# A change to a kernel

A Trainium2 kernel in raw Bass. Each change is traced through the code before it is run; then its result is given, and at the end why.

## The inputs

From the reference program:

~~~python
kernel_name = 'mk_gnn_resnorm_d1_gnn_r64_bde240'
_drawn_inputs = setup_inputs
def setup_inputs(seed: int=0):
    np.random.seed(seed)
    _w = jnp.asarray
    def _rec_inputs():
        import jax
        import jax.numpy as jnp
        _gk = jax.random.key(seed)
        x = -0.0005121 + 1.001 * jax.random.normal(jax.random.fold_in(_gk, 1), (100000, 64), jnp.float32)
        src = jax.random.randint(jax.random.fold_in(_gk, 2), (50000,), 0, 100000, jnp.int32)
        dst = jax.random.randint(jax.random.fold_in(_gk, 3), (50000,), 0, 100000, jnp.int32)
        _o = jnp.argsort(dst, stable=True)
        src = src[_o]
        dst = dst[_o]
        edge_attr_64 = -9.77346e-05 + 0.999888 * jax.random.normal(jax.random.fold_in(_gk, 12), (50000, 64), jnp.float32)
        return (x, src, dst, edge_attr_64)
    x, src, dst, edge_attr_64 = _rec_inputs()
    def _L0_gnn_setup():
        import jax, jax.numpy as jnp
        import numpy as np
        N_NODES = 50000
        N_EDGES = 12500
        D = 64
        H = 128
        key = jax.random.key(seed)
        ks = jax.random.split(key, 8)
        s = 0.05
        return {'nodes': jax.random.normal(ks[0], (N_NODES, D), jnp.float32), 'edges': jax.random.normal(ks[1], (N_EDGES, D), jnp.float32), 'We1': jax.random.normal(ks[2], (3 * D, H), jnp.float32) * s, 'be1': jnp.zeros((H,), jnp.float32), 'We2': jax.random.normal(ks[3], (H, D), jnp.float32) * s, 'be2': jnp.zeros((D,), jnp.float32), 'Wn1': jax.random.normal(ks[4], (2 * D, H), jnp.float32) * s, 'bn1': jnp.zeros((H,), jnp.float32), 'Wn2': jax.random.normal(ks[5], (H, D), jnp.float32) * s, 'bn2': jnp.zeros((D,), jnp.float32), 'senders': jax.random.randint(ks[6], (N_EDGES,), 0, N_NODES, jnp.int32), 'receivers': jax.random.randint(ks[7], (N_EDGES,), 0, N_NODES, jnp.int32)}
    _L0_gnn_all = _L0_gnn_setup()
    _L0_gnn_in = {k: v for k, v in _L0_gnn_all.items() if k in ('We1', 'be1', 'We2', 'be2', 'Wn1', 'bn1', 'Wn2', 'bn2')}
    del _L0_gnn_all
    return {'x': x, 'src': src, 'dst': dst, 'edge_attr_64': edge_attr_64, 'L0_gnn_We1': _L0_gnn_in['We1'], 'L0_gnn_be1': _L0_gnn_in['be1'], 'L0_gnn_We2': _L0_gnn_in['We2'], 'L0_gnn_be2': _L0_gnn_in['be2'], 'L0_gnn_Wn1': _L0_gnn_in['Wn1'], 'L0_gnn_bn1': _L0_gnn_in['bn1'], 'L0_gnn_Wn2': _L0_gnn_in['Wn2'], 'L0_gnn_bn2': _L0_gnn_in['bn2']}
def setup_inputs(seed=0):
    import zlib
    import numpy as np
    out = dict(_drawn_inputs(seed))
    spreads = {'L0_gnn_be1': (0.0, 0.8),
     'L0_gnn_be2': (0.0, 0.646),
     'L0_gnn_bn1': (0.0, 0.1),
     'L0_gnn_bn2': (0.0, 0.1)}
    factors = {'edge_attr_64': 3.648}
    for name, (base, spread) in spreads.items():
        noise = np.random.default_rng([zlib.crc32(name.encode()), seed]).standard_normal(out[name].shape)
        drawn = base * np.exp(spread * noise) if base else spread * noise
        out[name] = jnp.asarray(drawn.astype(out[name].dtype))
    for name, factor in factors.items():
        out[name] = (out[name] * factor).astype(out[name].dtype)
    return out
~~~

## The kernel

This version passes the check below. Parts that the changes do not touch are left out, as marked.

~~~python
from contextlib import ExitStack
import concourse.bass as bass
from concourse import mybir
P = 128
F32 = mybir.dt.float32
F32R = mybir.dt.float32r
BF16 = mybir.dt.bfloat16
F16 = mybir.dt.float16
AX_X = mybir.AxisListType.X
I32 = mybir.dt.int32
ALU = mybir.AluOpType
ACT = mybir.ActivationFunctionType
U = 4
GROUP = U * P
EPS = 1e-5
def gnn_resnorm(nc, x, src, dst, edges, we1, be1, we2, be2, wn1, bn1, wn2, bn2, out):
    N, D = x.shape
    E = src.shape[0]
    H = we1.shape[1]
    REC = H + 2
    EG = -(-E // GROUP)
    ETAIL = (E - (EG - 1) * GROUP) // U
    NG = -(-N // GROUP)
# ... lines 24 to 26 left out
    EPAIRS, NPAIRS = EG // 2, NG // 2
    ODD = 64
    IDS = ODD + EPAIRS
    SPAN = 3
    XWIN = SPAN * P
    assert EPAIRS <= ODD and U * IDS <= 512 and N >= XWIN
# ... lines 33 to 35 left out
    HALF = 2 * GROUP
    BLOCKS = HALF // P
    LAG = 4
    KNOWN_GROUPS = LAG - 2
# ... lines 40 to 45 left out
    assert HIGHS <= PLAN and ROWB <= PLAN and EROWS * ECOLS == E and N <= PLAN * PLAN * P and NPAIRS == EG and E + P <= EG * GROUP
    starts = nc.dram_tensor("starts", [PLAN, PLAN], I32, kind="Internal").ap()
    messages = nc.dram_tensor("messages", [EG * GROUP, REC], F32, kind="Internal").ap()
    bases = nc.dram_tensor("bases", [EPAIRS, U], I32, kind="Internal").ap()
    rels = nc.dram_tensor("rels", [EPAIRS, GROUP], F16, kind="Internal").ap()
# ... lines 51 to 58 left out
    with ExitStack() as ctx:
# ... lines 60 to 66 left out
        ident = sb("ident", [P, P])
        earlier = sb("earlier", [P, P])
        spare = sb("spare", [P, 1])
        before = sb("before", [PLAN, PLAN])
# ... lines 71 to 103 left out
        we2_sb = sb("we2_sb", [P, D])
        we2_t = sb("we2_t", [D, P])
        we2n = sb("we2n", [P, H])
        be2_c = sb("be2_c", [D, 1])
        be2n_b = sb("be2n_b", [P, H])
        wn1_a = sb("wn1_a", [D, H])
# ... lines 110 to 121 left out
        bases_row = sb("bases_row", [1, EPAIRS * U], I32)
# ... lines 123 to 146 left out
        windows = sb("windows", [P, 2, BLOCKS, REC])
        place = sb("place", [P, P])
        place_i = sb("place_i", [P, P], I32)
        half_base = sb("half_base", [P, BLOCKS])
        half_base_i = sb("half_base_i", [P, BLOCKS], I32)
        in_block = sb("in_block", [P, 2, BLOCKS])
        onehot = sb("onehot", [P, 2, BLOCKS, P])
# ... lines 154 to 176 left out
        ps_we2_t, ps_we2n, ps_be2n = ps_eh[0:D, 0:P], ps_eh[:, P:2 * P], ps_eh[:, 2 * P:3 * P]
        ps_faults = ps_new[0:1, 0:1]
        s_weights = sem("s_weights")
# ... lines 180 to 211 left out
        placed = sem("placed")
        base_moved = sem("base_moved")
        we2_turned = sem("we2_turned")
        we2_copied = sem("we2_copied")
        we2_joined = sem("we2_joined")
        we2_ready = sem("we2_ready")
        onehot_made = sem("onehot_made")
# ... lines 219 to 225 left out
        ids_laid = sem("ids_laid")
# ... lines 227 to 277 left out
        NWEIGHTS = 17
# ... lines 279 to 304 left out
        LAST = (NPAIRS + 1 + LAG) // 2
        def fast_pairs(eng, step, ahead=0, behind=0):
            for i in range(UNROLLED + behind):
                step(i)
            with eng.Fori(UNROLLED + behind, EPAIRS - 1 - ahead) as i:
                step(i)
            for i in range(EPAIRS - 1 - ahead, LAST + 1):
                step(i)
        def has_edges(i):
            return not isinstance(i, int) or i < EPAIRS
        def has_half(i, s, off=0):
            return not isinstance(i, int) or 0 <= 2 * i + s - LAG + off < NPAIRS
        def half_is(i, s, h):
            return isinstance(i, int) and 2 * i + s - LAG == h
        def is_last(h):
            return isinstance(h, int) and h == NPAIRS - 1
        def rows_of_half(t, h):
            return t[bass.ds(h * HALF, HALF), :].rearrange("(w p u) d -> p w (u d)", w=2, u=U)
        def load_x_of_half(eng, h, slot):
            for w in range(2):
                n = NTAIL if w == 1 and is_last(h) else P
                eng.dma_start(xt[0:n, slot, :, w, :],
                              x[bass.ds(h * HALF + w * GROUP, n * U), :].rearrange("(p u) d -> p u d", u=U))\
                   .then_inc(x_in[slot], 16)
        def load_rows_of_half(eng, t, h, tile, slot, s_done):
            if is_last(h):
                for w, n in ((0, P), (1, NTAIL)):
                    eng.dma_start(tile[0:n, 2 * slot + w, :], rows(t, 2 * h + w, n, D)).then_inc(s_done, 16)
            else:
                eng.dma_start(tile[:, 2 * slot:2 * slot + 2, :], rows_of_half(t, h)).then_inc(s_done, 16)
        def tile_rows(t, g):
            return t[bass.ds(g * GROUP, GROUP), :].rearrange("(u p) d -> p u d", u=U)
        def last_tile_rows(t):
            first = (EG - 1) * GROUP
            return (t[first:first + TFULL * P, :].rearrange("(u p) d -> p u d", p=P),
                    t[first + TFULL * P:E, :])
# ... lines 341 to 356 left out
        def _(sp):
# ... lines 358 to 362 left out
            for w, a in ((we1_er[:, :], we1[0:2 * D, :]), (we1_es[0:D, :], we1[0:D, :]),
                         (we1_es[D:2 * D, :], we1[2 * D:3 * D, :]), (we1_rr[0:D, :], we1[D:2 * D, :]),
                         (we1_rr[D:2 * D, :], we1[D:2 * D, :]), (we1_ss[0:D, :], we1[2 * D:3 * D, :]),
                         (we1_ss[D:2 * D, :], we1[2 * D:3 * D, :]), (we2_sb[:, :], we2), (wn1_a[:, :], wn1[0:D, :]),
# ... lines 367 to 369 left out
                         (be2_c[:, :], be2.rearrange("(d o) -> d o", o=1)),
                         (bn2_c[0:D, :], bn2.rearrange("(d o) -> d o", o=1)),
                         (bn2_c[D:2 * D, :], bn2.rearrange("(d o) -> d o", o=1))):
                sp.dma_start(w, a).then_inc(s_weights, 16)
# ... lines 374 to 392 left out
            def load_places(i):
                if not is_first(i):
                    sp.wait_ge(pick_made, i)
                sp.dma_start(rel_b[:, :], rels[bass.ds(i, 1), :].to_broadcast([P, GROUP])).then_inc(rel_in, 16)
# ... lines 397 to 409 left out
            def fast():
                def first_edges(h):
                    _, first = nc.values_load_multi_w_load_instructions(
                        starts_row[0:1, bass.ds(h * BLOCKS, BLOCKS)], engines=[mybir.EngineType.SP],
                        min_val=0, max_val=E, skip_runtime_bounds_check_because="they are counts of some of E edges")
                    return first
                def load_windows(h, first, slot, reused):
                    for w in range(2):
# ... lines 418 to 420 left out
                        for k in range(w * U, (w + 1) * U):
                            sp.dma_start(windows[:, slot, k, :], messages[bass.ds(first[k], BLOCK_EDGES), :])\
                              .then_inc(windows_in[slot], 16)
                def step(i):
                    for s in range(2):
                        h = 2 * i + s - LAG
                        load_next = has_half(i, s, 1)
                        if load_next:
                            first = first_edges(h + 1)
                        if not (isinstance(i, int) and not 0 < i <= EPAIRS):
                            sp.wait_ge(rec_out[s], 16 * i + 16 * (s == 1 and isinstance(i, int) and i == EPAIRS))
                            sp.sem_inc(sp_passed, 1)
                        if load_next:
                            load_windows(h + 1, first, 1 - s, not (half_is(i, s, -1) or half_is(i, s, 0)))
                        if has_edges(i + 1):
# ... lines 436 to 440 left out
            def general_path():
# ... lines 442 to 447 left out
                pairs(sp, 0, EPAIRS, store_recs)
                for s in range(2):
                    sp.wait_ge(rec_out[s], 16 * EPAIRS + 16 * s)
# ... lines 451 to 459 left out
                pairs(sp, 0, EPAIRS, load_rec)
# ... lines 461 to 471 left out
                with sp.Fori(0, NPAIRS // 2 - 2) as i:
                    for s in range(2):
                        load_nodes(i + 1, s)
                for s in range(2):
                    load_nodes(NPAIRS // 2 - 1, s)
            choose(sp, fast, general_path)
        @block.gpsimd
        def _(pool):
            pool.memset(ident[:, :], 0.0).then_inc(s_const, 1)
# ... lines 481 to 483 left out
            pool.iota(limit[:, :], pattern=[[GROUP, PLAN // BLOCKS], [0, BLOCKS]],
                      base=KNOWN_GROUPS * GROUP - BLOCK_EDGES, channel_multiplier=PLAN // BLOCKS * GROUP)\
                .then_inc(plan_iota, 1)
            pool.iota(place_i[:, :], pattern=[[1, U], [U, P // U]], base=0, channel_multiplier=0).then_inc(plan_iota, 1)
            pool.iota(half_base_i[:, :], pattern=[[P, BLOCKS]], base=0, channel_multiplier=0).then_inc(plan_iota, 1)
# ... lines 489 to 491 left out
            pool.affine_select(out=ident[:, :], in_=ident[:, :], compare_op=ALU.not_equal, fill=1.0,
# ... lines 493 to 496 left out
            pool.affine_select(out=before[:, :], in_=before[:, :], compare_op=ALU.is_gt, fill=0.0,
                               base=0, pattern=[[1, PLAN]], channel_multiplier=-1).then_inc(s_const2, 1)
            def gather_group(i, s, receivers):
                g = 2 * i + s
                pool.wait_ge(ids_staged, g + 1)
                if not is_first(i):
                    pool.wait_ge(e_turned, g - 1)
                pool.sem_inc(pool_passed, 1)
                for u in range(U):
                    if receivers:
                        pool.indirect_dma_start(
                            out=edge_recv[:, s, u, D:2 * D], out_offset=None, in_=x,
                            in_offset=bass.IndirectOffsetOnAxis(ap=gather_ids[:, s, 1, u:u + 1], axis=0))\
                            .then_inc(gathered[s], 16)
                        pool.indirect_dma_start(
                            out=sender[:, s, u * D:(u + 1) * D], out_offset=None, in_=x,
                            in_offset=bass.IndirectOffsetOnAxis(ap=gather_ids[:, s, 0, u:u + 1], axis=0))\
                            .then_inc(gathered[s], 16)
                    else:
                        pool.indirect_dma_start(
                            out=edge_recv[:, s, u, D:2 * D], out_offset=None, in_=x,
                            in_offset=bass.IndirectOffsetOnAxis(ap=gather_ids[:, s, 0, u:u + 1], axis=0))\
                            .then_inc(gathered[s], 16)
            gather_group(0, 0, True)
            gather_group(0, 1, False)
            gather_group(1, 0, True)
            def fast():
                gather_group(1, 1, False)
                def gather(i):
                    gather_group(i, 0, True)
# ... lines 527 to 532 stand in the diff
                gather_group(1, 1, True)
                def gather(i):
                    for s in range(2):
                        gather_group(i, s, True)
                with pool.Fori(2, EPAIRS) as i:
                    gather(i)
                pool.wait_ge(s_zeroed, 16 * ZPARTS)
                def scatter(i):
                    for s in range(2):
                        n = eparts(i, s)
                        for u in range(U):
                            k = U * (2 * i + s) + u
                            pool.wait_ge(row_made, k + 1)
                            pool.wait_ge(sum_copied, k + 1)
                            if not (is_first(i) and s == 0 and u == 0):
                                pool.wait_ge(scattered, 16 * k)
                            pool.sem_inc(pool_passed, 1)
                            pool.indirect_dma_start(
                                out=sums,
                                out_offset=bass.IndirectOffsetOnAxis(ap=row_id[0:n, u % 2:u % 2 + 1], axis=0),
                                in_=summed[0:n, u % 2, :], in_offset=None, compute_op=ALU.add)\
                                .then_inc(scattered, 16)
                pairs(pool, 0, EPAIRS, scatter)
            choose(pool, fast, general_path)
        @block.tensor
        def _(pe):
            def plan_count():
                pe.wait_ge(plan_onehots, 3)
                for k in range(ROWB):
                    mm = pe.matmul(ps_under, is_hi[:, k, :], under_lo[:, k, :], start=(k == 0), stop=(k == ROWB - 1))
                mm.then_inc(plan_counted, 1)
            def plan_sum():
                pe.wait_ge(plan_under, 1)
                pe.matmul(ps_starts, ident[0:PLAN, 0:PLAN], under[:, 0:PLAN], start=True, stop=False)
                pe.matmul(ps_starts, before[:, :], under[:, PLAN:PLAN + 1].to_broadcast([PLAN, PLAN]),
                          start=False, stop=True).then_inc(plan_summed, 1)
            def faults_sum():
                pe.wait_ge(faults_made, 3)
                for c in range(3):
                    mm = pe.matmul(ps_faults, faults[:, c:c + 1], ones[:, :], start=(c == 0), stop=(c == 2))
                mm.then_inc(faults_summed, 1)
            def stay_warm(bank, n):
                for k in range(n):
                    pe.matmul(bank[:, (k % U) * P:(k % U + 1) * P], ident[:, :], ident[:, :], start=True, stop=True)
            pe.wait_ge(s_const2, 3)
            stay_warm(ps_er, 36)
            plan_count()
            pe.wait_ge(ids_moved, 3)
            for e in range(2):
                for u in range(U):
                    t = pe.transpose(ps_ends[e][:, u * IDS:(u + 1) * IDS],
# ... lines 584 to 595 stand in the diff
                pe.wait_ge(edges_in[s], 16 * i + 16 + 16 * is_tail(i, s))
                pe.wait_ge(gathered[s], 2 * U * 16 * (i + 1) + U * 16 * s)
                if not (is_first(i) and s == 0):
                    pe.wait_ge(er_copied, g)
                    pe.wait_ge(s_copied, g)
                for u in range(U):
                    pe.transpose(ps_er[:, u * P:u * P + n], edge_recv[0:n, s, u, :], ident[0:n, 0:n])
# ... lines 603 to 608 stand in the diff
                pe.wait_ge(xlow_made, i + 1)
                pe.wait_ge(s_copied, g)
                pe.wait_ge(e_relu, g)
                for u in range(U):
                    for k in range(SPAN):
                        pe.matmul(ps_s[:, u * P:(u + 1) * P], xparts[:, u, k, :], pick[:, k, u * P:(u + 1) * P],
                                  start=(k == 0), stop=(k == SPAN - 1))
            def turn_senders(i):
                g = 2 * i + 1
                pe.wait_ge(edges_in[1], 16 * i + 16 + 16 * is_tail(i, 1))
                pe.wait_ge(gathered[1], U * 16 * (i + 1))
                pe.wait_ge(er_copied, g)
                for u in range(U):
                    t = pe.transpose(ps_er[:, u * P:(u + 1) * P], edge_recv[:, 1, u, :], ident[:, :])
                t.then_inc(e_turned, 1)
            def hide_picked(i):
                g = 2 * i + 1
                pe.wait_ge(er_copied, g + 1)
                pe.wait_ge(s_copied, g + 1)
                pe.wait_ge(e_relu, g)
                pe.matmul(ps_eh[:, :], we1_es[:, :], edge_recv_t[:, 1, :], start=True, stop=False)
                pe.matmul(ps_eh[:, :], we1_rr_hi[:, :], recv_t[:, :], start=False, stop=False)
                pe.matmul(ps_eh[:, :], we1_rr_lo[:, :], recv_t[:, :], start=False, stop=True)\
                  .then_inc(e_hidden, 1)
            def hide_edges(i, s):
                g = 2 * i + s
                n = P
                pe.wait_ge(er_copied, g + 1)
                pe.wait_ge(s_copied, g + 1)
                if not (is_first(i) and s == 0):
# ... lines 639 to 660 left out
            def turn_x(h, slot, first):
                if not first:
                    pe.wait_ge(node_copied, h)
                for u in range(U):
                    t = pe.transpose(ps_node[:, u * P:(u + 1) * P],
                                     xt[:, slot, u, :, :].rearrange("p w d -> p (w d)"), ident[:, :])
                t.then_inc(n_turned, 1)
            def hide_x(h, slot, first):
                pe.wait_ge(node_copied, h + 1)
                if not first:
                    pe.wait_ge(n_relu, 2 * h)
                for u in range(U):
                    for w in range(2):
                        pe.matmul(ps_nh2[w][:, u * P:(u + 1) * P], wn1_xx[w * D:(w + 1) * D, :],
                                  node_t[w * D:(w + 1) * D, slot, u * P:(u + 1) * P], start=(u == 0), stop=False)
            def new_nodes(h):
                pe.wait_ge(n_relu, 2 * h + 2)
                for u in range(U):
                    for w in range(2):
                        mm = pe.matmul(ps_msg[w * D:(w + 1) * D, u * P:(u + 1) * P], wn2_sb[:, :],
                                       nhid[:, w, u * P:(u + 1) * P], start=True, stop=True)
                mm.then_inc(n_new, 1)
            def turn_back(h, first):
                pe.wait_ge(n_summed, h + 1)
                if not first:
                    pe.wait_ge(n_centered, h)
                for u in range(U):
                    t = pe.transpose(ps_new[:, u * P:(u + 1) * P], sum_t[:, u * P:(u + 1) * P], ident[:, :])
                t.then_inc(n_back, 1)
            def edge_group(i, s):
# ... lines 691 to 697 stand in the diff
            message_edges(0, 0)
            def fast():
                def add_messages(h, slot, w):
                    for b in range(U):
                        mm = pe.matmul(ps_nh2[w][:, :].rearrange("p (u b r) -> p b u r", u=U, b=U)[:, b, :, :],
                                       windows[:, slot, U * w + b, 0:H],
                                       onehot[:, slot, U * w + b, :].rearrange("p (u r) -> p u r", u=U),
                                       start=False, stop=(b == U - 1))
                    mm.then_inc(n_hidden, 1)
                def turned_ahead(i, s):
                    return isinstance(i, int) and 1 < 2 * i + s <= LAG
                def turn_group(i, s):
                    if s == 0:
                        turn_edges(i, s)
                        return
                    if is_first(i):
                        pe.wait_ge(rr_low, 1)
                    pick_receivers(i)
                    turn_senders(i)
                def step(i):
                    for s in range(2):
                        h = 2 * i + s - LAG
                        first = half_is(i, s, 0)
                        edges_too, nodes_too = has_edges(i), has_half(i, s)
                        if is_first(i) and s == 0:
                            continue
                        if edges_too and not turned_ahead(i, s):
                            turn_group(i, s)
# ... lines 726 to 732 stand in the diff
                        elif edges_too:
                            hide_picked(i)
                        if nodes_too:
                            hide_x(h, s, first)
                        if has_half(i, s, -1):
                            pe.wait_ge(rec_made, 2 * i + s if edges_too else EG)
                            new_nodes(h - 1)
                        if nodes_too:
# ... lines 741 to 746 stand in the diff
                            turn_group(i + s, 1 - s)
                        if edges_too:
                            if has_half(i, s, -1):
                                pe.wait_ge(n_summed, h)
                            message_edges(i, s)
                        if has_half(i, s, -1):
                            turn_back(h - 1, half_is(i, s, 1))
                fast_pairs(pe, step, behind=1)
            def general_path():
                def edge_groups(i):
                    if not is_first(i):
                        edge_group(i, 0)
                    edge_group(i, 1)
                pairs(pe, 0, EPAIRS, edge_groups)
                def sum_group(i):
                    for s in range(2):
                        n = eparts(i, s)
                        pe.wait_ge(rec_in[s], 16 * i + 16)
                        for u in range(U):
                            k = U * (2 * i + s) + u
                            began = not (is_first(i) and s == 0 and u == 0)
                            if began:
                                pe.wait_ge(same_made, k)
                            pe.matmul(ps_ids[:, 0:n], recin[0:n, s, u, H:H + 1].to_broadcast([n, P]),
                                      ident[0:n, 0:n], start=True, stop=True).then_inc(ids_spread, 1)
                            pe.wait_ge(same_made, k + 1)
                            if began:
                                pe.wait_ge(sum_copied, k)
                            pe.matmul(ps_sum[0:n, :], same[0:n, u % 2, 0:n], recin[0:n, s, u, 0:H],
                                      start=True, stop=True).then_inc(sum_made, 1)
                pairs(pe, 0, EPAIRS, sum_group)
                pe.wait_ge(sum_copied, U * EG)
                def node_halves(i):
                    for s in range(2):
                        h = 2 * i + s
                        pe.wait_ge(x_in[s], 48 * i + (64 if isinstance(i, int) and h == NPAIRS - 1 else 48))
                        turn_x(h, s, is_first(i) and s == 0)
                        hide_x(h, s, is_first(i) and s == 0)
                        for w in range(2):
                            for u in range(U):
                                mm = pe.matmul(ps_nh2[w][:, u * P:(u + 1) * P], aggt[:, 2 * s + w, u * H:(u + 1) * H],
                                               ident[:, :], start=False, stop=(u == U - 1))
# ... lines 789 to 793 left out
                pairs(pe, 0, NPAIRS // 2, node_halves)
            choose(pe, fast, general_path)
        @block.scalar
        def _(act):
            def stage_ids(g, s, use, before=None):
                if not is_first(use):
                    act.wait_ge(gathered[s], 2 * U * 16 * use + U * 16 * s if before is None else before)
                act.activation(gather_ids[:, s, :, :],
                               end_ids[:, bass.ds(g, 1), :, :].rearrange("p g e u -> p (g e) u"), ACT.Copy)\
                   .then_inc(ids_staged, 1)
# ... lines 804 to 844 left out
            def stage_ahead(i, s):
                if not isinstance(i, int) or 2 * i + s + 3 < EG:
                    stage_ids(2 * i + s + 3, 1 - s, i + 1 + s)
            def stage_ahead_fast(i, s):
                if not isinstance(i, int) or 2 * i + s + 3 < EG:
                    before = U * 16 * (i + 1) if s == 0 else None
                    stage_ids(2 * i + s + 3, 1 - s, i + 1 + s, before)
            def edge_groups(i):
                for s in range(2):
                    if not (is_first(i) and s == 0):
                        copy_edges(i, s)
                        relu_edges(i, s)
                        if has_edges(i + 1):
                            load_rows(i + 1, s)
                    stage_ahead(i, s)
            def copy_nodes(h, slot, first):
                act.wait_ge(n_turned, h + 1)
                if not first:
                    act.wait_ge(n_hidden, 2 * h - 2)
                    act.wait_ge(n_summed, h - 1)
                act.activation(node_t[:, slot, :], ps_node[:, :], ACT.Copy).then_inc(node_copied, 1)
            def relu_nodes(h, w, first):
                act.wait_ge(n_hidden, 2 * h + w + 1)
                if not first:
                    act.wait_ge(n_new, h)
                act.activation(nhid[:, w, :], ps_nh2[w][:, :], ACT.Relu, bias=bn1_c[:, 0:1]).then_inc(n_relu, 1)
            def store_half(h, slot):
                if is_last(h):
                    for w, n in ((0, P), (1, NTAIL)):
                        act.wait_ge(n_normed, h + w + 1)
                        act.dma_start(rows(out, 2 * h + w, n, D), res[0:n, 2 * slot + w, :]).then_inc(res_out[slot], 16)
                else:
                    act.wait_ge(n_normed, h + 1)
                    act.dma_start(rows_of_half(out, h), res[:, 2 * slot:2 * slot + 2, :]).then_inc(res_out[slot], 16)
            def root_nodes(h, first):
                act.wait_ge(n_aggr, h + 1)
                if not first:
                    act.wait_ge(n_rstd, h)
                act.activation(std[:, :], meanvar[:, :, 1], ACT.Sqrt, bias=eps[:, 0:1]).then_inc(n_std, 1)
            for e, t in enumerate((src, dst)):
                act.dma_start(end_ids[:, 0, e, :], t[0:GROUP].rearrange("(p u) -> p u", u=U)).then_inc(first_ids_in, 16)
            with nc.allow_non_contiguous_dma(reason="ids of one group by tile"):
                for e, t in enumerate((src, dst)):
                    act.dma_start(end_ids[:, 1, e, :], t[GROUP:2 * GROUP].rearrange("(u p) -> p u", u=U))\
                       .then_inc(more_first_in, 16)
            act.wait_ge(s_const, 3)
            act.activation(warm[:, :], eps[:, :], ACT.Sqrt, bias=eps[:, 0:1]).then_inc(warmed, 1)
            act.wait_ge(first_ids_in, 32)
            stage_ids(0, 0, 0)
            act.wait_ge(ids_padded, 1)
            for e, t in enumerate((dst, src)):
                e = 1 - e
                by_pair = t[0:(EG - 2) * GROUP].rearrange("(q s r) -> s q r", s=2, r=GROUP)
                for s in range(2):
                    act.dma_start(id_rows[ODD * s:ODD * s + EPAIRS - 1, e, :], by_pair[s, :, :])\
                       .then_inc(more_ids_in, 16)
                act.dma_start(id_rows[EPAIRS - 1:EPAIRS, e, :],
                              t[(EG - 2) * GROUP:(EG - 1) * GROUP].rearrange("(g r) -> g r", g=1))\
                   .then_inc(more_ids_in, 16)
                act.dma_start(id_rows[IDS - 1:IDS, e, 0:ETAIL * U],
                              t[(EG - 1) * GROUP:E].rearrange("(g r) -> g r", g=1)).then_inc(more_ids_in, 16)
            act.wait_ge(more_first_in, 32)
            stage_ids(1, 1, 0)
            for s in range(2):
                load_rows(0, s)
# ... lines 910 to 920 stand in the diff
                    act.wait_ge(e_turned, 2 * i)
                act.activation(xparts[:, :, :, 0:D], xwin[:, :, :, :], ACT.Copy).then_inc(xhigh_made, 1)
            act.activation(we1_rr_hi[:, :], we1_rr[:, :], ACT.Copy).then_inc(rr_high, 1)
            copy_edges(0, 0)
            halve_receivers(0)
            relu_edges(0, 0)
            load_rows(1, 0)
            def fast():
                def load_x(h, slot, reused):
                    if reused:
                        act.wait_ge(n_turned, h - 1)
                    load_x_of_half(act, h, slot)
                def step(i):
                    for s in range(2):
                        h = 2 * i + s - LAG
                        first = half_is(i, s, 0)
                        edges_too, nodes_too = has_edges(i), has_half(i, s)
                        if edges_too and s == 0 and not is_first(i):
                            copy_edges(i, s)
                            if not nodes_too:
                                halve_receivers(i)
                        elif edges_too and s == 1:
# ... lines 943 to 949 stand in the diff
                        if s == 1 and edges_too:
                            store_rec(act, i, 0)
                        if s == 0 and not is_first(i) and has_edges(i - 1):
                            store_rec(act, i - 1, 1)
                        if edges_too and not (is_first(i) and s == 0):
                            relu_edges(i, s, picked=(s == 1))
                        if has_edges(i + 1) and not (is_first(i) and s == 0):
                            load_rows(i + 1, s)
                        if edges_too and nodes_too and s == 0:
                            halve_receivers(i)
                        if has_half(i, s, 2):
# ... lines 961 to 966 stand in the diff
                            stage_ahead_fast(i, s)
                fast_pairs(act, step, ahead=1, behind=2)
                for h in range(2 * LAST - LAG, NPAIRS):
                    store_half(h, h % 2)
            def general_path():
                edge_groups(0)
                with act.Fori(1, EPAIRS - 2) as i:
                    edge_groups(i)
                for i in range(EPAIRS - 2, EPAIRS):
                    edge_groups(i)
                def sum_group(i):
                    for s in range(2):
                        n = eparts(i, s)
                        for u in range(U):
                            k = U * (2 * i + s) + u
                            act.wait_ge(sum_made, k + 1)
                            if not (is_first(i) and s == 0 and u < 2):
                                act.wait_ge(scattered, 16 * (k - 1))
                            act.activation(summed[0:n, u % 2, :], ps_sum[0:n, :], ACT.Copy).then_inc(sum_copied, 1)
                pairs(act, 0, EPAIRS, sum_group)
                def node_halves(i):
                    for s in range(2):
                        h = 2 * i + s
                        first = is_first(i) and s == 0
                        copy_nodes(h, s, is_first(i))
                        for w in range(2):
                            relu_nodes(h, w, first)
                        root_nodes(h, first)
                        store_half(h, s)
                pairs(act, 0, NPAIRS // 2, node_halves)
            choose(act, fast, general_path)
            act.wait_ge(res_out[0], 16 * (NPAIRS // 2))
            act.wait_ge(res_out[1], 16 * (NPAIRS // 2) + 16)
        @block.vector
        def _(dve):
# ... lines 1002 to 1037 left out
            dve.tensor_tensor(is_hi[:, :, :], row_hi[:, :].unsqueeze(2).to_broadcast([EROWS, ROWB, HIGHS]),
                              count_to[:, 0:HIGHS].unsqueeze(1).to_broadcast([EROWS, ROWB, HIGHS]), ALU.is_equal)\
               .then_inc(plan_onehots, 1)
            dve.tensor_tensor(under_lo[:, :, :], row_lo[:, :].unsqueeze(2).to_broadcast([EROWS, ROWB, PLAN + 1]),
                              count_to[:, :].unsqueeze(1).to_broadcast([EROWS, ROWB, PLAN + 1]), ALU.is_lt)\
# ... lines 1043 to 1045 left out
            dve.tensor_tensor(under_lo[:, :, :], under_lo[:, :, :],
                              row_count[:, :].unsqueeze(2).to_broadcast([EROWS, ROWB, PLAN + 1]), ALU.mult)\
               .then_inc(plan_onehots, 1)
            def note_receivers(i, s):
                if not is_first(i):
                    dve.wait_ge(rec_out[s], 16 * i)
                dve.tensor_copy(rec[:, s, :, H:REC],
                                end_ids[:, bass.ds(2 * i + s, 1), 1, :].rearrange("p g u -> p (g u)")
                                .unsqueeze(2).to_broadcast([P, U, 2])).then_inc(dst_noted, 1)
            def make_rec(i, s):
                dve.wait_ge(e_msg, 2 * i + s + 1)
                dve.tensor_tensor(rec[:, s, :, 0:H], ps_msg[:, :].rearrange("p (u d) -> p u d", u=U),
                                  be2n_b[:, :].unsqueeze(1).to_broadcast([P, U, H]), ALU.add)\
# ... lines 1059 to 1067 left out
            dve.tensor_tensor(rel[ODD:IDS, :, :], natural,
                              tile_base[ODD:IDS, :].unsqueeze(2).to_broadcast([EPAIRS, U, P]), ALU.subtract)\
# ... lines 1070 to 1079 left out
            for e in range(2):
                for s in range(2):
                    q = (FIRST_GROUPS + 1 - s) // 2
                    dve.tensor_copy(end_ids[:, :, e, :].rearrange("p (q s) u -> p s q u", s=2)[:, s, q:EPAIRS, :],
                                    ps_ends[e][:, 0:U * IDS].rearrange("p (u c) -> p c u", u=U)
                                    [:, ODD * s + q:ODD * s + EPAIRS, :]).then_inc(ids_laid, 1)
            dve.tensor_copy(place[:, :], place_i[:, :]).then_inc(placed, 1)
            dve.tensor_copy(half_base[:, :], half_base_i[:, :]).then_inc(base_moved, 1)
            dve.tensor_copy(spare[:, :], row_id[:, 0:1]).then_inc(placed, 1)
# ... lines 1089 to 1116 left out
            def make_picks(i):
# ... lines 1118 to 1120 left out
                for k in range(SPAN):
                    pk = dve.tensor_scalar(pick[:, k, :], rel_b[:, :], spot[:, k:k + 1], None, ALU.is_equal)
# ... lines 1123 to 1132 left out
            dve.wait_ge(s_weights, 16 * NWEIGHTS)
            dve.wait_ge(we2_ready, 1)
            dve.wait_ge(rr_high, 1)
            dve.tensor_tensor(we1_rr_lo[:, :], we1_rr[:, :], we1_rr_hi[:, :], ALU.subtract).then_inc(rr_low, 1)
            dve.wait_ge(placed, 2)
            dve.wait_ge(first_ids_in, 32)
            dve.wait_ge(more_first_in, 32)
            def sum_nodes(h, slot, first):
                dve.wait_ge(n_new, h + 1)
                dve.wait_ge(node_copied, h + 1)
                if not first:
                    dve.wait_ge(n_back, h)
                dve.scalar_tensor_tensor(out=sum_t[:, :], in0=ps_msg[:, :], scalar=bn2_c[:, 0:1], in1=node_t[:, slot, :],
                                         op0=ALU.add, op1=ALU.add).then_inc(n_summed, 1)
            def node_stats(h, first):
                dve.wait_ge(n_back, h + 1)
                for u in range(2 * U):
                    st = dve.bn_stats(stats[:, u, :], ps_new[:, u * D:(u + 1) * D])
                st.then_inc(n_stats, 1)
                dve.wait_ge(n_stats, h + 1)
                if not first:
                    dve.wait_ge(n_std, h)
                dve.sem_inc(dve_passed, 1)
                for u in range(2 * U):
                    ag = dve.bn_aggr(meanvar[:, u, :], stats[:, u, :])
                ag.then_inc(n_aggr, 1)
            def norm_nodes(h, slot, use):
                result = res[:, 2 * slot:2 * slot + 2, :].rearrange("p w (u d) -> p u w d", u=U)
                if not is_first(use):
                    dve.wait_ge(res_out[slot], 16 * use)
                dve.wait_ge(n_aggr, h + 1)
                dve.tensor_tensor(result, ps_new[:, :].rearrange("p (u w d) -> p u w d", u=U, w=2),
                                  meanvar[:, :, 0].rearrange("p (u w) -> p u w", u=U).unsqueeze(3)
                                  .to_broadcast([P, U, 2, D]), ALU.subtract).then_inc(n_centered, 1)
                dve.wait_ge(n_std, h + 1)
                dve.reciprocal(rstd[:, :], std[:, :]).then_inc(n_rstd, 1)
                dve.wait_ge(n_centered, h + 1)
                dve.wait_ge(n_rstd, h + 1)
                halves = ((0, 1), (1, 2)) if is_last(h) else ((0, 2),)
                for w, v in halves:
                    part = result[:, :, w:v, :]
# ... lines 1174 to 1180 stand in the diff
                        dve.wait_ge(n_hidden, 2 * h - 2)
                    dve.tensor_tensor(in_block[:, slot, :], windows[:, slot, :, H], half_base[:, :], ALU.subtract)\
                       .then_inc(placed, 1)
# ... lines 1184 to 1189 stand in the diff
                def step(i):
                    for s in range(2):
                        h = 2 * i + s - LAG
                        if has_edges(i):
                            note_receivers(i, s)
# ... lines 1195 to 1201 stand in the diff
                            sum_nodes(h - 1, 1 - s, half_is(i, s, 1))
                        if s == 0 and has_edges(i) and not is_first(i):
                            make_receivers_low(i)
                        if s == 1 and has_edges(i + 1):
                            make_picks(i + 1)
                        if has_edges(i):
                            make_rec(i, s)
                fast_pairs(dve, step, behind=2)
            def general_path():
                dve.memset(zeros[:, :], 0.0).then_inc(zeros_made, 1)
                pairs(dve, 0, EPAIRS, edge_groups)
                def sum_group(i):
                    for s in range(2):
                        n = eparts(i, s)
                        for u in range(U):
                            k = U * (2 * i + s) + u
                            b = u % 2
                            began2 = not (is_first(i) and s == 0 and u < 2)
                            began = not (is_first(i) and s == 0 and u == 0)
                            receiver = recin[0:n, s, u, H:H + 1]
                            if u == 0:
                                dve.wait_ge(rec_in[s], 16 * i + 16)
                            dve.wait_ge(ids_spread, k + 1)
                            if began2:
                                dve.wait_ge(sum_made, k - 1)
                            dve.tensor_scalar(same[0:n, b, 0:n], ps_ids[0:n, 0:n], receiver, None, ALU.is_equal)\
                               .then_inc(same_made, 1)
                            dve.wait_ge(same_made, k + 1)
                            if began:
# ... lines 1231 to 1248 left out
                dve.wait_ge(placed, 2)
                pairs(dve, 0, EPAIRS, sum_group)
# ... lines 1251 to 1255 left out
                pairs(dve, 0, NPAIRS // 2, node_halves)
# ... lines 1257 to 1274 left out
~~~

## The check

Each version is built for the chip and then run in the instruction-level simulator with its race detector on. The run must end, and the outputs must be finite and agree with the reference within bounds. A version can fail by a data race, a semaphore race, a deadlock, NaN or inf, wrong values, a read of memory that it has not written, or a refusal by the build. The simulator fills memory that was never written with NaN and refuses most reads of bytes that still belong to an earlier tile.

## Change 1, to the kernel above

~~~diff
--- before.py
+++ after.py
@@ -527,6 +527,11 @@
                     gather_group(i, 1, False)
                 with pool.Fori(2, EPAIRS) as i:
                     gather(i)
+                for h in range(2 * EPAIRS - LAG, NPAIRS):
+                    pool.wait_ge(placed, h + 3)
+                    pool.tensor_tensor(onehot[:, h % 2, :, :], place[:, :].unsqueeze(1).to_broadcast([P, BLOCKS, P]),
+                                       in_block[:, h % 2, :].unsqueeze(2).to_broadcast([P, BLOCKS, P]), ALU.is_equal)\
+                        .then_inc(onehot_made, 1)
             def general_path():
                 pool.wait_ge(gathered[1], U * 16)
                 gather_group(0, 1, True)
@@ -584,12 +589,6 @@
                                      id_rows_f[:, e, :].rearrange("g (p u) -> g u p", u=U)[:, u, :],
                                      ident[0:IDS, 0:IDS])
             t.then_inc(ids_turned, 1)
-            pe.wait_ge(s_weights, 16 * NWEIGHTS)
-            pe.transpose(ps_we2_t, we2_sb[:, :], ident[:, :]).then_inc(we2_turned, 1)
-            pe.wait_ge(we2_copied, 1)
-            pe.matmul(ps_we2n, we2_t[:, :], wn1_a[:, :], start=True, stop=True)
-            pe.matmul(ps_be2n, be2_c[:, :].to_broadcast([D, P]), wn1_a[:, :], start=True, stop=True).then_inc(we2_joined, 1)
-            pe.wait_ge(we2_ready, 1)
             def turn_edges(i, s):
                 g = 2 * i + s
                 n = P
@@ -603,6 +602,13 @@
                 for v in range(2):
                     t = pe.transpose(ps_s[:, v * P:v * P + n], sender[0:n, s, v * P:(v + 1) * P], ident[0:n, 0:n])
                 t.then_inc(e_turned, 1)
+            turn_edges(0, 0)
+            pe.wait_ge(s_weights, 16 * NWEIGHTS)
+            pe.transpose(ps_we2_t, we2_sb[:, :], ident[:, :]).then_inc(we2_turned, 1)
+            pe.wait_ge(we2_copied, 1)
+            pe.matmul(ps_we2n, we2_t[:, :], wn1_a[:, :], start=True, stop=True)
+            pe.matmul(ps_be2n, be2_c[:, :].to_broadcast([D, P]), wn1_a[:, :], start=True, stop=True).then_inc(we2_joined, 1)
+            pe.wait_ge(we2_ready, 1)
             def pick_receivers(i):
                 g = 2 * i + 1
                 pe.wait_ge(pick_made, i + 1)
@@ -691,7 +697,6 @@
                 turn_edges(i, s)
                 hide_edges(i, s)
                 message_edges(i, s)
-            turn_edges(0, 0)
             plan_sum()
             hide_edges(0, 0)
             faults_sum()
@@ -726,7 +731,7 @@
                         if nodes_too:
                             pe.wait_ge(x_in[s], 32 * (i - 1))
                             turn_x(h, s, first)
-                        if has_half(i, s, -1):
+                        if has_half(i, s, -1) and has_edges(i + s - 1):
                             add_messages(h - 1, 1 - s, 1)
                         if edges_too and s == 0:
                             hide_edges(i, s)
@@ -741,6 +746,8 @@
                             pe.wait_ge(windows_in[s], 16 * BLOCKS * (i - 1))
                             pe.wait_ge(onehot_made, h + 1)
                             add_messages(h, s, 0)
+                        if nodes_too and not edges_too:
+                            add_messages(h, s, 1)
                         if turned_ahead(i + s, 1 - s):
                             if 2 * i + s == 3:
                                 stay_warm(ps_new, 20)
@@ -910,11 +917,11 @@
             act.wait_ge(warmed, 1)
             act.wait_ge(we2_turned, 1)
             act.activation(we2_t[:, :], ps_we2_t, ACT.Copy).then_inc(we2_copied, 1)
+            act.wait_ge(ids_laid, 4)
+            stage_ids(2, 0, 1)
             act.wait_ge(we2_joined, 1)
             act.activation(be2n_b[:, :], ps_be2n, ACT.Copy)
             act.activation(we2n[:, :], ps_we2n, ACT.Copy).then_inc(we2_ready, 1)
-            act.wait_ge(ids_laid, 4)
-            stage_ids(2, 0, 1)
             def halve_receivers(i):
                 act.wait_ge(xwin_in, 16 * U * (i + 1))
                 if not is_first(i):
@@ -943,7 +950,7 @@
                             copy_picked(i)
                         if nodes_too:
                             copy_nodes(h, s, first or half_is(i, s, 1))
-                        if has_half(i, s, -1):
+                        if has_half(i, s, -1) and has_edges(i + s - 1):
                             relu_nodes(h - 1, 1, half_is(i, s, 1))
                         if has_half(i, s, -2):
                             root_nodes(h - 2, half_is(i, s, 2))
@@ -961,6 +968,8 @@
                             load_x(h + 2, s, nodes_too)
                         if nodes_too:
                             relu_nodes(h, 0, first)
+                        if nodes_too and not edges_too:
+                            relu_nodes(h, 1, first)
                         if has_half(i, s, -2):
                             store_half(h - 2, s)
                         if edges_too:
@@ -1174,7 +1183,7 @@
                     dve.tensor_tensor(part, part, rstd[:, :].rearrange("p (u w) -> p u w", u=U)[:, :, w:v].unsqueeze(3)
                                       .to_broadcast([P, U, v - w, D]), ALU.mult).then_inc(n_normed, 1)
             def fast():
-                def make_onehots(h, slot, use):
+                def make_onehots(h, slot, use, by_block, alone):
                     dve.wait_ge(windows_in[slot], 16 * BLOCKS * (use + 1))
                     dve.wait_ge(base_moved, h + 1)
                     if not is_first(use):
@@ -1184,6 +1193,14 @@
                     dve.wait_ge(placed, h + 3)
                     dve.tensor_scalar(half_base[:, :], half_base[:, :], float(HALF), None, ALU.add)\
                        .then_inc(base_moved, 1)
+                    if not alone:
+                        return
+                    if by_block:
+                        for k in range(BLOCKS):
+                            oh = dve.tensor_scalar(onehot[:, slot, k, :], place[:, :], in_block[:, slot, k:k + 1], None,
+                                                   ALU.is_equal)
+                        oh.then_inc(onehot_made, 1)
+                        return
                     dve.tensor_tensor(onehot[:, slot, :, :], place[:, :].unsqueeze(1).to_broadcast([P, BLOCKS, P]),
                                       in_block[:, slot, :].unsqueeze(2).to_broadcast([P, BLOCKS, P]), ALU.is_equal)\
                        .then_inc(onehot_made, 1)
@@ -1195,7 +1212,7 @@
                         if has_half(i, s, -2):
                             node_stats(h - 2, half_is(i, s, 2))
                         if has_half(i, s):
-                            make_onehots(h, s, i - 2)
+                            make_onehots(h, s, i - 2, s == 1, has_edges(i))
                         if has_half(i, s, -2):
                             norm_nodes(h - 2, s, i - 3)
                         if has_half(i, s, -1):
~~~

### Trace

1. Hunks in order.
 - Pool `fast`: a loop over h in `range(2 * EPAIRS - LAG, NPAIRS)` waits `placed`, writes `onehot[:, h % 2]` and increments `onehot_made`.
 - PE preamble: the we2 block (`ps_we2_t`, `ps_we2n`, `ps_be2n` in `ps_eh`; `we2_turned`, `we2_copied`, `we2_joined`, `we2_ready`) is cut here and put back after `turn_edges(0, 0)`, which moves up.
 - PE `step`: `add_messages(h - 1, 1 - s, 1)` gains a guard, and tail halves do w=1 at once (`ps_nh2[1]`, `n_hidden`).
 - ACT preamble: `stage_ids(2, 0, 1)` and its `ids_laid` wait move ahead of `we2_joined`.
 - ACT `step`: `relu_nodes(.., 1, ..)` gets the same guard and tail addition.
 - DVE: `make_onehots` takes `by_block` and `alone`. It uses eight `tensor_scalar` calls for s=1, and returns early when there are no edges.

2. Sizes. E=50000 gives EG=98 and EPAIRS=49. N=100000 gives NG=196 and NPAIRS=98. LAG=4, BLOCKS=8, LAST=51. Half h=2i+s-4 has parity s, so `h % 2` equals the slot. DVE skips the one-hot when `has_edges(i)` is false, that is at i=49 (h=94,95) and i=50 (h=96,97). At i=51 `has_half(i, s)` is false. Pool's range is 94 to 97, exactly those four. A symbolic i gives true, so no half is missed or made twice.

3. Is `placed` h+3 the right count on Pool? DVE increments `placed` for `place`, then for `spare`, then once per `in_block`. Half 0 makes it 3 and half 94 makes it 97, so the wait covers both `place` and `in_block(94)`.

4. May Pool overwrite `onehot` slot 0 for h=94 while PE still reads half 92? DVE writes `in_block(94)` after `dve.wait_ge(n_hidden, 2 * h - 2)` = 186, which is two increments for each of halves 0 to 92. Pool follows that through `placed`. In the other direction, DVE writes `in_block(96)` after `n_hidden` 190. Those increments come from `add_messages(94, ...)`, behind `onehot_made` 95, which Pool's read of `in_block(94)` precedes. Both directions are ordered.

5. Two engines now increment `onehot_made`. Can Pool's increment for 94 meet PE's wait of 94, meant for half 93? At (48,1) PE waits `onehot_made` 94 and only afterwards runs `message_edges(48, 1)`. DVE's `make_rec(48, 1)` waits `e_msg` 98, and only then reaches step (49,0), where `in_block(94)` is made. Pool's increment therefore comes after PE's wait has passed. From 95 on, Pool alone increments. No semaphore race here.

6. Legality on Pool. `onehot`, `place` and `in_block` come from `sb`, with no PSUM operand. They start at partition 0, and the shapes [128,8,128] and broadcast forms match the DVE call. Each Q7 core reads only its own 16 partitions, and the inputs come from DVE behind a semaphore, so the warning about consecutive Pool instructions (the Trainium skill, GPSIMD reference) has nothing to bite on. The Trainium skill does not list `is_equal` for Pool; some doubt remains there.

7. The `by_block` form. For s=1, each k compares `place[:, :]` with `in_block[:, slot, k:k + 1]`, a [P,1] fp32 scalar, into `onehot[:, slot, k, :]`. That has the same values and layout as the broadcast compare. `dve.wait_ge(placed, h + 3)` stands before it, so the scalar is not stale. The last of eight DVE instructions increments, and the DVE queue is strict FIFO. The intervening `half_base` add touches other bytes.

8. PE tail, step (49,0), h=94. `turn_x(94)` runs. The guard asks `has_edges(48)`, which is true, so w=1 of half 93 runs and `n_hidden` becomes 188. `hide_x(94)` waits `n_relu` 188. ACT supplies it with `relu_nodes(93, 1)`, whose guard is the same, right after `copy_nodes(94)`. `new_nodes(93)` follows. Then `windows_in[0]` is awaited at 128*48, all eight blocks of slot 0's 48th load, and `onehot_made` at 95. Both w=0 and w=1 of half 94 follow, so `n_hidden` is 189 and 190.

9. ACT at (49,0) then waits `n_hidden` 189 and `n_new` 94, which `new_nodes(93)` gave, and then 190 for w=1. `n_relu` reaches 190. At (49,1) the guard `has_edges(49)` is false on both engines, so half 94 is not repeated. PE's `hide_x(95)` waits `n_relu` 190 before refilling either `ps_nh2` bank. `new_nodes(94)` also waits 190. The order of increments, 94w0, 94w1, 95w0, is the old order, so `n_hidden` thresholds keep their meaning, those of window reuse on SP included.

10. Is there a cycle in the tail? ACT's `copy_nodes(95)` needs `n_summed` 94, from DVE `sum_nodes(93)` at (49,0). Before that DVE needs `n_std` 93, from ACT `root_nodes(92)`, which stands after `relu_nodes(93, 1)` and needs only `n_hidden` 188. PE's wait for `onehot_made` 95 needs `in_block(94)`, which DVE makes before `norm_nodes(92)`. PE's `turn_back(93)` waits `n_summed` 94 and `n_centered` 93, both from DVE at (49,0). ACT's root of 93 at (49,1) follows that. No edge closes backward.

11. The end. At (50,1) half 97 takes both w, making `n_hidden` 196 and `n_relu` 196. At (51,0) `new_nodes(97)` waits 196, with no extra `add_messages`. At the start `has_edges(i+s-1)` is true, so nothing changes there. Symbolic `i + s - 1` is not an int, so it is also true. Hence 98 halves with two increments each.

12. `turn_edges(0, 0)` earlier on PE. It waits `edges_in[0]` 16 and `gathered[0]` 128. The gathers need `ids_staged` 1, from `stage_ids(0, 0, 0)`. `load_rows(0, s)` stands on ACT before `act.wait_ge(we2_turned, 1)`. Neither needs the we2 work, so the move makes no cycle in the printed lines.

13. Could its outputs land on a bank still being read? It writes `ps_er` and `ps_s`; the aliases of `ps_ends` and `ps_under` are left out. The we2 chain that used to precede it waited on ACT's `we2_ready`, and ACT reached that before `ids_laid`, so that chain never ordered the DVE reads of `ps_ends` either. Its PSUM tensors all lie in `ps_eh`, and `hide_edges(0, 0)`, which writes `ps_eh`, still stands after `pe.wait_ge(we2_ready, 1)`. No printed ordering is lost.

14. ACT's `stage_ids(2, 0, 1)` waits `ids_laid` 4 and `gathered[0]` 128. `ids_laid` comes from DVE copies of `ps_ends`, whose PE transposes precede the moved blocks, and the printed DVE wait on `we2_ready` stands after those copies. PE waits meanwhile for `we2_ready` and holds nothing that `ids_laid` is shown to need. DVE lines 1070 to 1079 are left out. `gather_group(1, 0)` still needs `ids_staged` 3 and `e_turned` 1, both of which come. The staging sequence 0, 1, 2 is unchanged.

15. Weighing. No fault was found. The riskiest new access is Pool's write of `onehot[:, h % 2]`, ordered by `pool.wait_ge(placed, h + 3)` behind DVE's `n_hidden` wait of 2h-2; the shared `onehot_made` is separated by the `e_msg` wait in `make_rec(48, 1)`. What remains is Pool's acceptance of `is_equal` and the unseen preamble lines. The forecast is a pass.

Verdict before the run: it passes the check (chance of passing: 83 in 100).

### Result

The version was refused by the build.

~~~text
AssertionError: tensor_tensor on nc.gpsimd: is_equal with in0 dt.float32, in1 dt.float32 and out dt.float32 has no Pool-engine datapath: with a floating-point out the Pool engine runs only pow, or add, subtract and mult on floating-point inputs (neuron-cc: NCC_IBIR766 "the Pool engine only supports pow/add/subtract/mult for float TensorTensor", or NCC_IXCG966 / NCC_IXCG083 when in0 is a 32- or 64-bit integer); use nc.vector.tensor_tensor
  line 478, in gnn_resnorm: @block.gpsimd
  line 561, in _: choose(pool, fast, general_path)
  line 301, in choose: fast()
  line 532, in fast: pool.tensor_tensor(onehot[:, h % 2, :, :], place[:, :].unsqueeze(1).to_broadcast([P, BLOCKS, P]),
~~~

## Trying a fix

The build refuses line 532, the `pool.tensor_tensor` in the loop that change 1 added to Pool's `fast`: `is_equal` with fp32 `place`, `in_block` and `onehot`. By the message, a Pool `tensor_tensor` with a float output runs only pow, or add, subtract and mult on float inputs. Step 6 left this as a doubt. Lines 561, 301 and 478 are only the calls that lead there. The tail halves 94 to 97 still need their one-hots, each with one `onehot_made`, since `make_onehots` returns early when `alone` is false. The message names the vector engine, and DVE already holds both forms of the compare, so removing the Pool loop and the early return is enough. The other printed Pool compute calls are `memset`, `iota` and `affine_select`, not this compare.

~~~diff
--- before.py
+++ after.py
@@ -528,9 +528,4 @@
                 with pool.Fori(2, EPAIRS) as i:
                     gather(i)
-                for h in range(2 * EPAIRS - LAG, NPAIRS):
-                    pool.wait_ge(placed, h + 3)
-                    pool.tensor_tensor(onehot[:, h % 2, :, :], place[:, :].unsqueeze(1).to_broadcast([P, BLOCKS, P]),
-                                       in_block[:, h % 2, :].unsqueeze(2).to_broadcast([P, BLOCKS, P]), ALU.is_equal)\
-                        .then_inc(onehot_made, 1)
             def general_path():
                 pool.wait_ge(gathered[1], U * 16)
@@ -1184,5 +1179,5 @@
                                       .to_broadcast([P, U, v - w, D]), ALU.mult).then_inc(n_normed, 1)
             def fast():
-                def make_onehots(h, slot, use, by_block, alone):
+                def make_onehots(h, slot, use, by_block):
                     dve.wait_ge(windows_in[slot], 16 * BLOCKS * (use + 1))
                     dve.wait_ge(base_moved, h + 1)
@@ -1194,6 +1189,4 @@
                     dve.tensor_scalar(half_base[:, :], half_base[:, :], float(HALF), None, ALU.add)\
                        .then_inc(base_moved, 1)
-                    if not alone:
-                        return
                     if by_block:
                         for k in range(BLOCKS):
@@ -1213,5 +1206,5 @@
                             node_stats(h - 2, half_is(i, s, 2))
                         if has_half(i, s):
-                            make_onehots(h, s, i - 2, s == 1, has_edges(i))
+                            make_onehots(h, s, i - 2, s == 1)
                         if has_half(i, s, -2):
                             norm_nodes(h - 2, s, i - 3)
~~~

No Pool compare remains, and DVE raises `onehot_made` once for each of the 98 halves. Its wait on `n_hidden` of 2h - 2 still guards each slot, and the tail matmuls meet those counts: 188 before half 95, 190 before half 96. The build stopped before any run, so the earlier `turn_edges(0, 0)`, the reordered `stage_ids(2, 0, 1)` and PSUM aliases on left-out lines remain untested. A pass is likely. Chance of passing: 85 in 100.

The patched version passed the check.

The run confirms the cause: with the Pool loop and the early return gone, the patched version builds and passes, though it was not run on a chip. "No Pool compare remains" is true only of the `tensor_tensor`: Pool's `affine_select` calls keep their `compare_op`, and the message does not concern them. The patch cures the fault by giving the compare to the engine that ran it before. It gives up one part of the change, Pool making the one-hots of halves 94 to 97 beside DVE; the `by_block` form, paired tail matmuls and reordered preamble stay, none tested alone.

## Why change 1 failed

The rule that decides is the build's own, given in its message: the instruction form, the ALU op and the dtypes together have to suit the engine, whatever the memory and ordering. Before the change this compare stood on `dve`, and its engine is what protected it. Semaphores, buffer reuse and loop bounds play no part in the refusal.

On a chip. The build refuses this version, so no program exists and nothing reaches a chip.

The trace in hindsight. Step 6 went wrong. It checked memory, start partition, shapes and the warning about Pool instructions, wrote "some doubt remains there" of `is_equal`, and moved on. That the shapes "match the DVE call" tested nothing about the engine: that DVE accepts the call does not show that Pool does.

The printed code set out the case to be judged: `ALU.is_equal` in a `pool.tensor_tensor`, with `place` and `onehot` allocated by `sb` without the `I32` that `place_i` carries. Apart from waits and semaphore increments, the other Pool instructions printed are `memset`, `iota`, `affine_select` and indirect DMAs; every other printed `is_equal` compare stands on `dve`. The default dtype of `sb` stands on left-out lines; with float32, as the message reports it, the build's rule for Pool settles a refusal.

Steps 9 and 11 hold for the tail that the patched version keeps: `n_hidden` 189 and 190 for half 94, and 196 at the end. Step 10 is inexact where it writes "needs only `n_hidden` 188": `relu_nodes(93, 1)` also waits `n_new` 93, and `root_nodes(92)` waits `n_aggr` 93. Both counts come from work that stands earlier, `new_nodes(92)` and `node_stats(92)`, so they close no cycle. Step 15 listed the decisive doubt as a remainder and still forecast a pass.

To carry over. When a compute instruction is put on Pool, check the triple of instruction form, ALU op and dtypes against what Pool accepts, apart from memory and ordering. By the message, a `tensor_tensor` with a floating-point out runs there only as pow, or as add, subtract or mult on floating-point inputs, so `is_equal` is refused, while DVE accepts the same compare.
